# A change to a kernel

A Trainium2 kernel in raw Bass. Each change is traced through the code before it is run; then its result is given, and at the end why.

## The inputs

The reference program's inputs, by name, type and shape:

~~~text
x: float32 [64, 128, 128]
ctx_1024: float32 [64, 77, 128]
L0_attn_w_in: float32 [128, 128]
L0_attn_b_in: float32 [128]
L0_attn_conv_w: float32 [128, 128, 3]
L0_attn_conv_b: float32 [128]
L0_attn_A_log: float32 [128, 16]
L0_attn_D: float32 [128]
L0_attn_w_B: float32 [16, 128]
L0_attn_b_B: float32 [16]
L0_attn_w_C: float32 [16, 128]
L0_attn_b_C: float32 [16]
L0_attn_w_d1: float32 [8, 128]
L0_attn_b_d1: float32 [8]
L0_attn_w_d2: float32 [128, 8]
L0_attn_b_d2: float32 [128]
L0_attn_w_out: float32 [128, 128]
L0_attn_b_out: float32 [128]
L0_xattn_Wq: float32 [1024, 128]
L0_xattn_bq: float32 [1024]
L0_xattn_Wkv: float32 [2048, 128]
L0_xattn_bkv: float32 [2048]
L0_xattn_Wo: float32 [128, 1024]
L0_xattn_bo: float32 [128]
L0_ffn_w1: float32 [128, 512]
L0_ffn_b1: float32 [512]
L0_ffn_w2: float32 [512, 128]
L0_ffn_b2: float32 [128]
L1_attn_g1: float32 [128]
L1_attn_Wq: float32 [1024, 128]
L1_attn_Wkv: float32 [128, 128]
L1_attn_Wout: float32 [128, 1024]
L1_attn_g2: float32 [128]
L1_xattn_Wq: float32 [128, 128]
L1_xattn_bq: float32 [128]
L1_xattn_Wk: float32 [128, 128]
L1_xattn_bk: float32 [128]
L1_xattn_Wv: float32 [128, 128]
L1_xattn_bv: float32 [128]
L1_ffn_w1_w: float32 [512, 128]
L1_ffn_w1_s: float32 [512]
L1_ffn_w2_w: float32 [512, 128]
L1_ffn_w2_s: float32 [512]
L1_ffn_h1_w: float32 [512, 512]
L1_ffn_h1_s: float32 [512]
L1_ffn_h2_w: float32 [512, 512]
L1_ffn_h2_s: float32 [512]
L1_ffn_w3_w: float32 [128, 512]
L1_ffn_w3_s: float32 [128]
~~~

## The kernel

This version passes the check below. Parts that the changes do not touch are left out, as marked.

~~~python
from contextlib import ExitStack
import numpy as np
import concourse.bass as bass
from concourse import mybir
F32 = mybir.dt.float32
BF16 = mybir.dt.bfloat16
I32 = mybir.dt.int32
ALU = mybir.AluOpType
ACT = mybir.ActivationFunctionType
AX = mybir.AxisListType.X
BATCH, SEQ, C, CTX = 64, 128, 128, 77
TOK, CTOK = BATCH * SEQ, BATCH * CTX
# ... lines 13 to 17 left out
FC = FF // 128
class Track:
    def __init__(self, nc, ctx, name, steps):
        self.sem = ctx.enter_context(nc.semaphore(name))
        self.steps = steps.split()
        self.turn = 0
    def step(self, name):
        assert self.steps[self.turn] == name, (self.steps[self.turn], name)
        self.turn = (self.turn + 1) % len(self.steps)
        return self.sem, 1
    def at(self, name, r):
        return self.sem, len(self.steps) * r + self.steps.index(name) + 1
def begun(r):
    return not isinstance(r, int) or r >= 0
def at_columns(eng, first, n):
    return bass.ds(first if isinstance(first, int) else eng.snap(first), n)
def wait_all(eng, *marks):
    marks = [(sem, v if isinstance(v, int) else eng.snap(v)) for sem, v in marks]
    for sem, v in marks:
        eng.wait_ge(sem, v)
# ... lines 38 to 47 left out
def ssm_phase(nc, S, W):
    NB = 4
    G = BATCH // NB
    N = NB * SEQ
# ... lines 52 to 55 left out
    with ExitStack() as ctx:
        def sb(name, shape, dt=F32):
            return ctx.enter_context(nc.sbuf_tensor("a_" + name, shape, dt))
        def ps(name, shape=(128, 512), dt=F32):
            return ctx.enter_context(nc.psum_tensor("a_" + name, list(shape), dt))
        def tr(name, steps):
            return Track(nc, ctx, "a_" + name, steps)
        xf = sb("xf", [128, 2, N])
        xt = sb("xt", [128, 2, N])
        xo = sb("xo", [128, 2, N])
        small = sb("small", [128, 16, NB])
        f1 = sb("f1", [128, N])
        f2 = sb("f2", [128, N])
# ... lines 69 to 71 left out
        conv = sb("conv", [128, N])
# ... lines 73 to 85 left out
        t1 = sb("t1", [128, N])
        t2 = sb("t2", [128, N])
        t3 = sb("t3", [128, N])
        decay = [ps("decay0"), ps("decay1")]
        pc = [ps("pc0"), ps("pc1")]
        py = ps("py")
        pf = ps("pf")
# ... lines 93 to 95 left out
        load_t = ctx.enter_context(nc.semaphore("a_load_t"))
        store = ctx.enter_context(nc.semaphore("a_store"))
        stored_b = ctx.enter_context(nc.semaphore("a_stored_b"))
# ... lines 99 to 105 stand in the diff
        exp_t = tr("exp", "decay")
        pec = tr("pec", "c")
        pey = tr("pey", "y")
# ... lines 109 to 112 left out
        st = tr("st", "sq ln rstd sq2 ln2 rstd2")
        pet = tr("pet", "center var out var2")
        def b4(ap):
            return ap.rearrange("p (b l) -> p b l", b=NB)
        def over(ap):
            return ap.unsqueeze(2).to_broadcast([128, NB, SEQ])
        def unit(g, p, k, lag, main, tail):
            if k >= lag:
                return (g, p, k - lag, SLOTS * g + k - lag) if main else None
            return (g - 1, 1 - p, k - lag + SLOTS, SLOTS * g + k - lag) if tail else None
# ... lines 123 to 127 left out
        with nc.Block() as block:
# ... lines 129 to 162 left out
            def _(pool):
                gp = nc.gpsimd
# ... lines 165 to 187 left out
                def step(g, p, front, main, tail):
                    q = 1 - p
                    for k in range(SLOTS):
                        if main:
                            r = SLOTS * g + k
                            if k == 0:
                                pool.wait_ge(*gf.at("u", g))
                            pool.wait_ge(spread[k % 4], 16 * (4 * g + k // 4 + 1))
                            if begun(r - 4):
                                pool.wait_ge(*vs.at("scan", r - 4))
                            gp.tensor_tensor(bx[:, k % 4, :], bcopy[:, k % 4, :], drive_u[:, p, :],
                                             ALU.mult).then_inc(*bxt.step("bx"))
                        if tail and k == 4:
                            pool.wait_ge(*vt.at("y", g - 1))
                            gp.tensor_tensor(t1[:], t1[:], gate[:, q, :], ALU.mult).then_inc(*gt.step("gated"))
                        lead(front_pool, g, p, k, front)
# ... lines 204 to 207 left out
            def _(pe):
                mm = nc.tensor.matmul
                def sum_y(g, p, k, main, tail):
                    if u := unit(g, p, k, 4, main, tail):
                        gu, _, j, r = u
                        pe.wait_ge(*vs.at("prod", r))
                        if j == 0 and begun(gu - 1):
                            pe.wait_ge(*vt.at("y", gu - 1))
                        mm(py[:], S["ident"][:], prod[:, j % 4, :], start=j == 0, stop=j == SLOTS - 1
                           ).then_inc(*pey.step("y"))
                def step(g, p, front, main, tail):
                    q = 1 - p
                    for k in range(SLOTS):
                        if u := unit(g, p, k, 1, main, tail):
                            gu, pu, j, r = u
                            if j == 0:
                                pe.wait_ge(*gf.at("lo", gu))
                            if begun(r - 2):
                                pe.wait_ge(*vs.at("prod", r - 2))
                            mm(pc[j % 2][:], S["sel"][:, STATES + j, :], bc3[:, pu, :], start=True, stop=True
                               ).then_inc(*pec.step("c"))
                        sum_y(g, p, k, main, tail)
                        if tail:
                            tail_pe(k, g - 1, q)
                        lead(front_pe, g, p, k, front)
                def front_pe(k, g, q):
                    if k == 0:
                        pe.wait_ge(*vf.at("sum", g))
                        if begun(g - 1):
                            pe.wait_ge(*sf.at("relu", g - 1))
# ... lines 238 to 244 stand in the diff
                        pe.wait_ge(*sf.at("rstd", g))
                        mm(pf[:], W["w_in"], f1[:], start=True, stop=True).then_inc(*pef.step("h"))
                    if k == 6:
                        pe.wait_ge(*sf.at("h", g))
                        mm(b4(pf[:]), W["conv"][:, 0, :], hpad[:, :, 0:SEQ], start=True, stop=False)
                    if k == 7:
                        for t in (1, 2):
                            op = mm(b4(pf[:]), W["conv"][:, t, :], hpad[:, :, t:t + SEQ], start=False, stop=t == 2)
                        op.then_inc(*pef.step("conv"))
                    if k == 13:
                        pe.wait_ge(*gf.at("silu", g))
                        pe.wait_ge(*sf.at("e2", g))
                        pe.wait_ge(*sf.at("conv", g))
# ... lines 258 to 260 left out
                        mm(pf[:], S["w_delta"][:], hs[:, q, :], start=True, stop=True).then_inc(*pef.step("z"))
                def tail_pe(k, g, q):
                    if k == 6:
# ... lines 264 to 266 left out
                        mm(pt[:], S["center"][:], t1[:], start=True, stop=True).then_inc(*pet.step("center"))
                    if k == 7:
                        pe.wait_ge(*st.at("sq", g))
                        mm(pv[:], S["mean"][:], t2[:], start=True, stop=True).then_inc(*pet.step("var"))
                    if k == 10:
                        pe.wait_ge(*vt.at("norm", g))
                        pe.wait_ge(load_t, 16 * g + 16)
                        mm(pt[:], S["center2"][:], xt[:, q, :], start=True, stop=False)
                        mm(pt[:], S["cw_out"][:], t1[:], start=False, stop=True).then_inc(*pet.step("out"))
                    if k == 12:
# ... lines 277 to 279 left out
                        mm(pv[:], S["mean"][:], t2[:], start=True, stop=True).then_inc(*pet.step("var2"))
# ... lines 281 to 284 left out
            def _(act):
                A = nc.scalar.activation
                act.wait_ge(*zero.at("hpad", 0))
                nc.scalar.preload_act_table_set("natural_log_exp_and_others")
                def front_act(k, g, q):
                    if k == 1:
# ... lines 291 to 297 stand in the diff
                        act.wait_ge(*sf.at("lnv", g))
                        A(small[:, 3, :], small[:, 2, :], ACT.Exp, scale=-0.5).then_inc(*sf.step("rstd"))
                    if k == 5:
# ... lines 301 to 303 left out
                        for b in range(NB):
                            op = A(h0[:, b, :], b4(pf[:])[:, b, :], ACT.Identity, scale=small[:, 3, b:b + 1],
                                   bias=W["b_in"])
# ... lines 307 to 318 stand in the diff
                    if k == 11:
                        act.wait_ge(*gf.at("cz", g))
                        A(f1[:], zc[:], ACT.Exp, scale=-1.0).then_inc(*sf.step("e1"))
                        act.wait_ge(*sf.at("e1", g))
                        A(f1[:], f1[:], ACT.Ln, bias=1.0).then_inc(*sf.step("ln1"))
                        act.wait_ge(*sf.at("ln1", g))
                        A(f1[:], f1[:], ACT.Exp, scale=-1.0).then_inc(*sf.step("sg1"))
                    if k == 12:
                        act.wait_ge(*vf.at("clip", g))
                        A(sig[:], pf[:], ACT.Exp, scale=-1.0).then_inc(*sf.step("e2"))
                        act.wait_ge(*sf.at("e2", g))
                        A(sig[:], sig[:], ACT.Ln, bias=1.0).then_inc(*sf.step("ln2"))
                        act.wait_ge(*sf.at("ln2", g))
                        A(sig[:], sig[:], ACT.Exp, scale=-1.0).then_inc(*sf.step("sg2"))
                    if k == 13:
# ... lines 334 to 337 left out
                        A(bcf[:], pv[0:96, :], ACT.Identity, bias=W["b_bc"]).then_inc(*sf.step("bc"))
                        if begun(g - 2):
                            act.wait_ge(*pec.at("c", SLOTS * (g - 1) - 1))
                        A(bc3[:, q, :], pv[0:96, :], ACT.Identity, bias=W["b_bc"]).then_inc(*sf.step("hi"))
                    if k == 14:
                        act.wait_ge(*pef.at("z", g))
                        A(f2[:], pf[:], ACT.Abs, bias=S["b_delta"]).then_inc(*sf.step("absz"))
                        act.wait_ge(*sf.at("absz", g))
                        A(f2[:], f2[:], ACT.Exp, scale=-1.0).then_inc(*sf.step("ez"))
# ... lines 347 to 369 left out
                def step(g, p, front, main, tail):
                    for k in range(SLOTS):
# ... lines 372 to 383 left out
                        if main and k == 12:
# ... lines 385 to 387 left out
                            act.dma_start(xt[:, p, :], xin[:, here]).then_inc(load_t, 16)
# ... lines 389 to 400 left out
            def _(dve):
# ... lines 402 to 405 left out
                def front_dve(k, g, q):
                    if k == 0:
                        dve.wait_ge(load, 16 * g + 16)
                        V.tensor_reduce(small[:, 0, :], b4(xf[:, q, :]), AX, ALU.add).then_inc(*vf.step("sum"))
                    if k == 1:
                        dve.wait_ge(*pef.at("mean", g))
                        if begun(g - 1):
# ... lines 413 to 430 stand in the diff
                        dve.wait_ge(*pey.at("y", SLOTS * g + SLOTS - 1))
                        SC(out=t1[:], in0=hs[:, q, :], scalar=W["D"], in1=py[:], op0=ALU.mult, op1=ALU.add
                           ).then_inc(*vt.step("y"))
                    if k == 9:
                        dve.wait_ge(*st.at("rstd", g))
                        V.tensor_tensor(t1[:], pt[:], t3[:], ALU.mult).then_inc(*vt.step("norm"))
                    if k == 15:
# ... lines 438 to 440 left out
                        SC(out=xo[:, q, :], in0=pt[:], scalar=S["c_bout"], in1=t3[:], op0=ALU.add,
                           op1=ALU.mult).then_inc(*vt.step("out"))
                def step(g, p, front, main, tail):
                    for k in range(SLOTS):
                        if tail and k == 4:
                            tail_dve(k, g - 1, 1 - p)
                        if u := unit(g, p, k, 2, main, tail):
                            _, _, j, r = u
                            dve.wait_ge(*exp_t.at("decay", r))
                            dve.wait_ge(*bxt.at("bx", r))
                            V.tensor_tensor_scan(state[:, j % 2, :], decay[j % 2][:], bx[:, j % 4, :],
                                                 0.0, ALU.mult, ALU.add).then_inc(*vs.step("scan"))
                            dve.wait_ge(*vs.at("scan", r))
                            dve.wait_ge(*pec.at("c", r))
                            if begun(r - 4):
                                dve.wait_ge(*pey.at("y", r - 4))
                            V.tensor_tensor(prod[:, j % 4, :], state[:, j % 2, :], pc[j % 2][:], ALU.mult
                                            ).then_inc(*vs.step("prod"))
                        if tail and k != 4:
                            tail_dve(k, g - 1, 1 - p)
                        lead(front_dve, g, p, k, front)
# ... lines 462 to 464 left out
def prepare_phase(nc, S, W):
    with ExitStack() as ctx:
        def ps(name):
            return ctx.enter_context(nc.psum_tensor("p_" + name, [128, 512], F32))
# ... lines 469 to 534 left out
                V.tensor_scalar(cs3[:], S["center"], W["s3"], None, ALU.mult).then_inc(*vmade.step("cs3"))
# ... lines 536 to 567 left out
def cross_phase(nc, S, W):
    NB = 2
    G = BATCH // NB
    N = NB * SEQ
# ... lines 572 to 577 left out
    with ExitStack() as ctx:
        def sb(name, shape, dt=F32):
            return ctx.enter_context(nc.sbuf_tensor("b_" + name, shape, dt))
        def ps(name, width=512):
            return ctx.enter_context(nc.psum_tensor("b_" + name, [128, width], F32))
        def tr(name, steps):
            return Track(nc, ctx, "b_" + name, steps)
        xf = sb("xf", [128, 2, N])
        cf = sb("cf", [128, 2, NC])
        xt = sb("xt", [128, 2, N])
# ... lines 588 to 599 left out
        t1 = sb("t1", [128, N])
        t2 = sb("t2", [128, N])
# ... lines 602 to 605 left out
        py = ps("py")
# ... lines 607 to 610 left out
        load_t = ctx.enter_context(nc.semaphore("b_load_t"))
# ... lines 612 to 622 left out
        vsum = tr("vsum", "sum inv")
# ... lines 624 to 627 left out
        peo = tr("peo", "out var")
        so = tr("so", "sq ln rstd")
        vo = tr("vo", "sum out")
# ... lines 631 to 636 left out
        def unit(g, p, d, lag, main, tail):
            if d >= lag:
                return (g, p, d - lag, SLOTS * g + d - lag) if main else None
            return (g - 1, 1 - p, d - lag + SLOTS, SLOTS * g + d - lag) if tail else None
        with nc.Block() as block:
# ... lines 642 to 672 left out
            def _(pool):
                gp = nc.gpsimd
                gp.memset(ones[:], 1.0).then_inc(*one.step("ones"))
                pool.wait_ge(*one.at("ones", 0))
                def step(g, p, front, main, tail):
                    q = 1 - p
                    for d in range(SLOTS):
                        if u := unit(g, p, d, 0, main, tail):
                            _, _, j, r = u
                            pool.wait_ge(*vsum.at("inv", r))
                            if begun(r - 2):
                                pool.wait_ge(*pet.at("t", r - 2))
                            gp.tensor_tensor(heads(pn[:, j % 2, :]), heads(e[:, j % 2, :]), over(inv[:, j % 2, :], CTX),
                                             ALU.mult).then_inc(*pnt.step("n"))
                        if front and d == 1:
                            pool.wait_ge(load, 16 * g + 32)
                            if begun(g - 1):
                                pool.wait_ge(*pes.at("s", SLOTS * g - 1))
                            gp.tensor_tensor(xs[:, q, :], xf[:, q, :], ones[:], ALU.add).then_inc(*xst.step("x"))
# ... lines 692 to 820 left out
            def _(dve):
                V = nc.vector
                def step(g, p, front, main, tail):
                    q = 1 - p
                    for d in range(SLOTS):
                        if u := unit(g, p, d, 0, main, tail):
# ... lines 827 to 833 left out
                            V.tensor_tensor(e[:, j % 2, :].rearrange("p (i h k) -> p i h k", i=2, k=CTX), banks(pscore[:]),
                                            both.unsqueeze(3).to_broadcast([128, 2, QH, CTX]),
                                            ALU.subtract).then_inc(*vmax.step("sub"))
                        if u := unit(g, p, d, 2, main, tail):
                            gu, pu, j, r = u
                            b, c = j // 2, QH * (j % 2)
                            dve.wait_ge(*pea.at("a", r))
                            V.tensor_tensor(attn[:, pu, c:c + QH, SEQ * b:SEQ * (b + 1)],
                                            pattn[:].rearrange("p (i t) -> p i t", i=QH),
                                            over(W["bv"][:, c:c + QH], SEQ), ALU.add).then_inc(*vatt.step("attn"))
                        if tail and d == 2:
                            dve.wait_ge(*peo.at("out", g - 1))
                            dve.wait_ge(load_t, 16 * g)
                            V.scalar_tensor_tensor(out=t1[:], in0=pout[:, 0:N], scalar=S["c_bo"][:, 0:1], in1=xt[:, q, :],
                                                   op0=ALU.add, op1=ALU.add).then_inc(*vo.step("sum"))
                        if u := unit(g, p, d, 0, main, tail):
                            _, _, j, r = u
                            dve.wait_ge(*expt.at("e", r))
                            V.tensor_reduce(total[:, j % 2, :], heads(e[:, j % 2, :]), AX, ALU.add
                                            ).then_inc(*vsum.step("sum"))
                            dve.wait_ge(*vsum.at("sum", r))
                            V.reciprocal(inv[:, j % 2, :], total[:, j % 2, :]).then_inc(*vsum.step("inv"))
                        if tail and d == 3:
# ... lines 857 to 859 left out
                            V.tensor_tensor(xo[:, q, :], t1[:], t3[:], ALU.mult).then_inc(*vo.step("out"))
                drive(dve, G, step)
def gelu_phase(nc, S, W):
    NB = 4
    G = BATCH // NB
# ... lines 865 to 870 stand in the diff
            return ctx.enter_context(nc.sbuf_tensor("c_" + name, shape, dt))
        def ps(name):
            return ctx.enter_context(nc.psum_tensor("c_" + name, [128, 512], F32))
        def tr(name, steps):
            return Track(nc, ctx, "c_" + name, steps)
        xf = sb("xf", [128, 2, N])
        xt = sb("xt", [128, 2, N])
        xo = sb("xo", [128, 2, N])
        hb = sb("hb", [128, 2, N])
        left = sb("left", [128, 2, N])
        frac = sb("frac", [128, 4, N])
        gl = sb("gl", [128, 4, N])
        ones = sb("ones", [96, N], BF16)
        offset = sb("offset", [128, 1])
# ... lines 885 to 891 stand in the diff
        ph = [ps("ph0"), ps("ph1")]
        po = [ps("po0"), ps("po1")]
        pc = ps("pc")
        pv = ps("pv")
        pg = [ps("pg0"), ps("pg1")]
        load = ctx.enter_context(nc.semaphore("c_load"))
        load_t = ctx.enter_context(nc.semaphore("c_load_t"))
        store = ctx.enter_context(nc.semaphore("c_store"))
        set_up = tr("set_up", "left right offset ones")
# ... lines 901 to 908 stand in the diff
        pe2 = tr("pe2", "o")
        so = tr("so", "sq ln rstd")
        vo = tr("vo", "out")
        vobround = tr("vobround", "o")
        vsum = tr("vsum", "s")
        peo = tr("peo", "center var")
        def unit(g, k, lag, main, tail):
            if k >= lag:
                return (g, k - lag, FC * g + k - lag) if main else None
            return (g - 1, k - lag + FC, FC * g + k - lag) if tail else None
# ... lines 919 to 930 left out
        with nc.Block() as block:
            @block.sync
            def _(sp):
# ... lines 934 to 941 stand in the diff
                        if begun(g - 1):
                            wait_all(sp, peh.at("h", FC * g - 1), (load, 16 * g + 16))
                        else:
                            sp.wait_ge(load, 16 * g + 16)
                        sp.dma_start(xf[:, 1 - p, :], xres[:, ahead]).then_inc(load, 16)
                    if late:
                        done = at_columns(sp, (g - 2) * N, N)
                        sp.wait_ge(*vo.at("out", g - 2))
                        sp.dma_start(xres[:, done], xo[:, p, :]).then_inc(store, 16)
# ... lines 951 to 953 left out
            @block.gpsimd
            def _(pool):
# ... lines 956 to 971 stand in the diff
                                             ).then_inc(*padd.step("y"))
                drive3(pool, step)
            @block.tensor
            def _(pe):
                mm = nc.tensor.matmul
# ... lines 977 to 982 stand in the diff
                                pe.wait_ge(load, 16 * g + 16)
                            if begun(r - 2):
                                pe.wait_ge(*fixed.at("x", r - 2))
# ... lines 986 to 1005 stand in the diff
            def _(act):
                A = nc.scalar.activation
                nc.scalar.preload_act_table_set("gelu_and_others")
# ... lines 1009 to 1020 stand in the diff
                            act.wait_ge(*vfix.at("left", r))
                            if begun(r - 4):
                                act.wait_ge(*padd.at("y", r - 4))
                            A(gl[:, j, :], left[:, j % 2, :], ACT.Gelu, bias=at_left[:]).then_inc(*knots.step("left"))
                            if begun(r - 2):
# ... lines 1026 to 1035 stand in the diff
                            act.wait_ge(*so.at("ln", g - 2))
                            A(t3[:], t3[:], ACT.Exp, scale=-0.5).then_inc(*so.step("rstd"))
                            nc.scalar.preload_act_table_set("gelu_and_others")
                drive3(act, step)
            @block.vector
            def _(dve):
                V = nc.vector
                V.memset(at_left[:], -FINE).then_inc(*set_up.step("left"))
                V.memset(at_right[:], 0.25 - FINE).then_inc(*set_up.step("right"))
                V.memset(offset[:], FINE).then_inc(*set_up.step("offset"))
                V.memset(ones[:], 1.0).then_inc(*set_up.step("ones"))
                def step(g, p, main, tail, late):
# ... lines 1048 to 1088 stand in the diff
    G = BATCH // NB
    N = NB * SEQ
    SLOTS = 8
# ... lines 1092 to 1096 left out
    with ExitStack() as ctx:
        def sb(name, shape, dt=F32):
            return ctx.enter_context(nc.sbuf_tensor("d_" + name, shape, dt))
        def ps(name, width=512):
            return ctx.enter_context(nc.psum_tensor("d_" + name, [128, width], F32))
        def tr(name, steps):
            return Track(nc, ctx, "d_" + name, steps)
        xf = sb("xf", [128, 2, N])
        xt = sb("xt", [128, 2, N])
# ... lines 1106 to 1109 left out
        sq = sb("sq", [128, 2, 2 * N])
# ... lines 1111 to 1120 left out
        t1 = sb("t1", [128, N])
        t2 = sb("t2", [128, N])
# ... lines 1123 to 1130 left out
        load_t = ctx.enter_context(nc.semaphore("d_load_t"))
# ... lines 1132 to 1134 left out
        sf = tr("sf", "sq ln rstd")
        vf = tr("vf", "xn v")
# ... lines 1137 to 1148 left out
        peo = tr("peo", "out0 out1 var center var2")
        so = tr("so", "sq ln rstd sq2 ln2 rstd2")
        vo = tr("vo", "norm sum out")
# ... lines 1152 to 1154 left out
        def piece(table, g, p, k, front, main):
# ... lines 1156 to 1158 left out
            gu, pu = (g + 1, 1 - p) if ahead else (g, p)
# ... lines 1160 to 1168 left out
        with nc.Block() as block:
            @block.sync
            def _(sp):
                def step(g, p, front, main, tail):
                    q = 1 - p
                    if main:
                        here = at_columns(sp, g * N, N)
                        if begun(g - 1):
                            if begun(g - 2):
                                both = [(load_t, 16 * g), vo.at("sum", g - 2)]
                                wait_all(sp, *(both if p == 0 else reversed(both)))
                            else:
                                sp.wait_ge(load_t, 16 * g)
                        sp.dma_start(xt[:, p, :], xres[:, here]).then_inc(load_t, 16)
                    if front and not (isinstance(g, int) and g + 2 >= G):
                        ahead = at_columns(sp, (g + 2) * N, N)
                        if begun(g):
                            wait_all(sp, (load, 16 * g + 32), vf.at("xn", g))
                        else:
                            sp.wait_ge(load, 16)
                        sp.dma_start(xf[:, p, :], xres[:, ahead]).then_inc(load, 16)
                    if tail:
                        back = at_columns(sp, (g - 1) * N, N)
                        sp.wait_ge(*vo.at("out", g - 1))
                        sp.dma_start(xres[:, back], xo[:, q, :]).then_inc(store, 16)
# ... lines 1194 to 1197 left out
            def _(pool):
                gp = nc.gpsimd
# ... lines 1200 to 1206 left out
                def step(g, p, front, main, tail):
                    for j in range(UNITS):
                        if main:
                            r = UNITS * g + j
                            for odd in range(2):
                                pool.wait_ge(*ext.at(f"e{odd}", r))
                                half = pr[:, j % 2, odd, :].rearrange("p (i t) -> p i t", i=QP)
                                gp.tensor_tensor(half, half, keep[:].unsqueeze(1).to_broadcast([128, QP, SEQ]), ALU.mult
                                                 ).then_inc(*gmt.step(f"m{odd}"))
# ... lines 1216 to 1388 left out
            def _(dve):
                V = nc.vector
                SC = V.scalar_tensor_tensor
                def step(g, p, front, main, tail):
                    q = 1 - p
                    for k in range(SLOTS):
                        if u := piece(UNIT, g, p, k, front, main):
                            gu, pu, i, r, bank = u
# ... lines 1397 to 1415 left out
                        if u := piece(LENGTH, g, p, k, front, main):
                            gu, pu, i, r, bank = u
# ... lines 1418 to 1422 left out
                        if u := summed(g, p, k, main, tail):
                            gu, pu, j, r = u
# ... lines 1425 to 1436 left out
                            V.tensor_tensor(t1[:], t1[:], xt[:, q, :], ALU.add).then_inc(*vo.step("sum"))
# ... lines 1438 to 1443 left out
def single_phase(nc, S, W):
    NB = 4
    G = BATCH // NB
    N = NB * SEQ
    NC = NB * CTX
    xres = S["x"]
    with ExitStack() as ctx:
        def sb(name, shape, dt=F32):
            return ctx.enter_context(nc.sbuf_tensor("e_" + name, shape, dt))
        def ps(name):
            return ctx.enter_context(nc.psum_tensor("e_" + name, [128, 512], F32))
        def tr(name, steps):
            return Track(nc, ctx, "e_" + name, steps)
        xf = sb("xf", [128, 2, N])
        cf = sb("cf", [128, 2, NC])
        xt = sb("xt", [128, 2, N])
# ... lines 1460 to 1466 left out
        small = sb("small", [128, 3, NB])
        t1 = sb("t1", [128, N])
        t2 = sb("t2", [128, N])
# ... lines 1470 to 1475 left out
        po = ps("po")
# ... lines 1477 to 1479 left out
        load_t = ctx.enter_context(nc.semaphore("e_load_t"))
        store = ctx.enter_context(nc.semaphore("e_store"))
        pef = tr("pef", "q k v")
        sf = tr("sf", "q k")
        vf = tr("vf", "v")
# ... lines 1485 to 1488 left out
        peo = tr("peo", "out var")
        so = tr("so", "sq ln rstd")
        vo = tr("vo", "sum out")
# ... lines 1492 to 1571 left out
                def step(g, p, front, main, tail):
                    if main:
                        pool.wait_ge(*vm.at("inv", g))
                        if begun(g - 1):
                            pool.wait_ge(*pem.at("t", g - 1))
                        nc.gpsimd.tensor_tensor(heads(pn[:]), heads(e[:]), over(small[:, 2, :]), ALU.mult
                                                ).then_inc(*gm.step("n"))
# ... lines 1579 to 1583 left out
                def step(g, p, front, main, tail):
                    q = 1 - p
                    if tail:
                        act.wait_ge(*vo.at("sum", g - 1))
                        A(t2[:], t1[:], ACT.Square).then_inc(*so.step("sq"))
                    if main:
                        act.wait_ge(*vm.at("sub", g))
                        A(e[:], e[:], ACT.Exp, scale=C ** -0.5).then_inc(*sm.step("e"))
                    if front:
                        act.wait_ge(*pef.at("q", g + 1))
                        A(qt[:, q, :], pq[:], ACT.Identity, bias=W["xbq"]).then_inc(*sf.step("q"))
                        act.wait_ge(*pef.at("k", g + 1))
                        A(kt[:, q, :], pk[:, 0:NC], ACT.Identity, bias=W["xbk"]).then_inc(*sf.step("k"))
                    if tail:
                        act.wait_ge(*peo.at("var", g - 1))
                        A(t3[:], pv[:], ACT.Ln, bias=S["eps"]).then_inc(*so.step("ln"))
                        act.wait_ge(*so.at("ln", g - 1))
                        A(t3[:], t3[:], ACT.Exp, scale=-0.5).then_inc(*so.step("rstd"))
                    if main:
                        act.wait_ge(*pem.at("t", g))
                        A(pt_sb[:, p, :], ptr[0:CTX, :], ACT.Copy).then_inc(*sm.step("p"))
# ... lines 1605 to 1624 left out
                        V.tensor_tensor(heads(e[:]), scores, over(small[:, 0, :]), ALU.subtract).then_inc(*vm.step("sub"))
                        dve.wait_ge(*sm.at("e", g))
                        V.tensor_reduce(small[:, 1, :], heads(e[:]), AX, ALU.add).then_inc(*vm.step("sum"))
# ... lines 1628 to 1638 left out
def ffn_phase(nc, S, W):
    NB = 4
    G = BATCH // NB
    N = NB * SEQ
    SLOTS = 2 * FC
    xres = S["x"]
    with ExitStack() as ctx:
        def sb(name, shape, dt=F32):
            return ctx.enter_context(nc.sbuf_tensor("f_" + name, shape, dt))
        def ps(name):
            return ctx.enter_context(nc.psum_tensor("f_" + name, [128, 512], F32))
        def tr(name, steps):
            return Track(nc, ctx, "f_" + name, steps)
        xf = sb("xf", [128, 2, N])
        xt = sb("xt", [128, 2, N])
# ... lines 1654 to 1656 left out
        hb = sb("hb", [128, FC, N])
        hc = sb("hc", [128, FC, N])
        t1 = sb("t1", [128, N])
        t2 = sb("t2", [128, N])
# ... lines 1661 to 1663 left out
        po = ps("po")
# ... lines 1665 to 1668 left out
        load_t = ctx.enter_context(nc.semaphore("f_load_t"))
        store = ctx.enter_context(nc.semaphore("f_store"))
        pef = tr("pef", "ab")
        sf = tr("sf", "tanh")
        vf = tr("vf", "half prod")
        pem = tr("pem", "h")
        sm = tr("sm", "gelu")
        peo = tr("peo", "out var")
        so = tr("so", "sq ln rstd")
        vo = tr("vo", "sum out")
# ... lines 1679 to 1797 left out
                            V.tensor_tensor(t1[:], po[:], xt[:, q, :], ALU.add).then_inc(*vo.step("sum"))
# ... lines 1799 to 1805 left out
def setup_phase(nc, S, A, L):
    with ExitStack() as ctx:
# ... lines 1808 to 1813 left out
        po = ctx.enter_context(nc.psum_tensor("s_po", [128, 512], F32))
# ... lines 1815 to 1818 left out
        W = S["W"]
# ... lines 1820 to 1835 left out
                nc.tensor.matmul(po[:, 0:128], wo[:], S["center"][:], start=True, stop=True)
                nc.tensor.matmul(po[:, 128:129], S["center"][:], W["b_out"], start=True, stop=True
                                 ).then_inc(*made.step("p"))
# ... lines 1839 to 1869 left out
    at, out = 0, {}
# ... lines 1871 to 1877 left out
        def sb(name, shape, dt=F32):
            return ctx.enter_context(nc.sbuf_tensor(name, shape, dt))
        S, W = {}, {}
# ... lines 1881 to 1920 left out
def kernel(**inputs):
# ... lines 1922 to 1925 left out
    I = {k: _np.asarray(v) for k, v in inputs.items()}
# ... lines 1927 to 1941 left out
    wb = dict(wq=chunks(I["L0_xattn_Wq"]), bq=col(I["L0_xattn_bq"], PAIRS),
# ... lines 1943 to 1950 left out
              f1=I["L1_ffn_w1_w"].T, f2=I["L1_ffn_w2_w"].T, s1=col(I["L1_ffn_w1_s"], FC), s2=col(I["L1_ffn_w2_s"], FC),
# ... lines 1952 to 1956 left out
    center = one - f(1 / 128)
    consts = dict(ident=one, mean=_np.full((128, 128), 1 / 128, f), mean_all=_np.full((128, 128), 1 / 16384, f),
                  center=center, center2=2 * center, pair=_np.kron(_np.eye(2, dtype=f), _np.ones((64, 64), f)),
# ... lines 1960 to 1965 left out
    given, A = {}, {}
# ... lines 1967 to 1969 left out
        A[name] = nc.dram_tensor("in_" + name, a.shape, _mybir.dt.from_np(a.dtype), kind="ExternalInput").ap()
# ... lines 1971 to 1974 left out
~~~

## The check

Each version is built for the chip and then run in the instruction-level simulator with its race detector on. The run must end, and the outputs must be finite and agree with the reference within bounds. A version can fail by a data race, a semaphore race, a deadlock, NaN or inf, wrong values, a read of memory that it has not written, or a refusal by the build. The simulator fills memory that was never written with NaN and refuses most reads of bytes that still belong to an earlier tile.

## Change 1, to the kernel above

~~~diff
--- before.py
+++ after.py
@@ -99,7 +99,7 @@
         spread = [ctx.enter_context(nc.semaphore(f"a_spread{i}")) for i in range(4)]
         zero = tr("zero", "hpad")
         dzero = tr("dzero", "decay0 decay1")
-        vf = tr("vf", "sum sub ssum csum csub cssum clip")
+        vf = tr("vf", "sum sub csub clip")
         sf = tr("sf", "sq lnv rstd h conv csq clnv crstd e1 ln1 sg1 e2 ln2 sg2 bc hi absz ez lz relu mid")
         pef = tr("pef", "mean var h conv bc z")
         gf = tr("gf", "cz silu gate r1 lo delta u")
@@ -238,7 +238,7 @@
                         mm(pf[:, 0:NB], S["mean_all"][:], small[:, 0, :], start=True, stop=True
                            ).then_inc(*pef.step("mean"))
                     if k == 3:
-                        pe.wait_ge(*vf.at("ssum", g))
+                        pe.wait_ge(*sf.at("sq", g))
                         mm(pf[:, 0:NB], S["mean_all"][:], small[:, 1, :], start=True, stop=True
                            ).then_inc(*pef.step("var"))
                     if k == 5:
@@ -291,7 +291,9 @@
                         act.wait_ge(*vf.at("sub", g))
                         if begun(g - 1):
                             act.wait_ge(*gf.at("delta", g - 1))
-                        A(f2[:], f1[:], ACT.Square).then_inc(*sf.step("sq"))
+                        for b in range(NB):
+                            op = A(b4(f2[:])[:, b, :], b4(f1[:])[:, b, :], ACT.Square, accum_out=small[:, 1, b:b + 1])
+                        op.then_inc(*sf.step("sq"))
                     if k == 3:
                         act.wait_ge(*pef.at("var", g))
                         A(small[:, 2, :], pf[:, 0:NB], ACT.Ln, bias=S["eps"]).then_inc(*sf.step("lnv"))
@@ -307,12 +309,17 @@
                         op.then_inc(*sf.step("h"))
                     if k == 7:
                         act.wait_ge(*pef.at("conv", g))
-                        A(conv[:], pf[:], ACT.Identity, bias=W["conv_b"]).then_inc(*sf.step("conv"))
+                        for b in range(NB):
+                            op = A(b4(conv[:])[:, b, :], b4(pf[:])[:, b, :], ACT.Identity, bias=W["conv_b"],
+                                   accum_out=small[:, 4, b:b + 1])
+                        op.then_inc(*sf.step("conv"))
                     if k == 9:
                         act.wait_ge(*vf.at("csub", g))
-                        A(f2[:], f1[:], ACT.Square).then_inc(*sf.step("csq"))
+                        for b in range(NB):
+                            op = A(b4(f2[:])[:, b, :], b4(f1[:])[:, b, :], ACT.Square, accum_out=small[:, 5, b:b + 1])
+                        op.then_inc(*sf.step("csq"))
                     if k == 10:
-                        act.wait_ge(*vf.at("cssum", g))
+                        act.wait_ge(*sf.at("csq", g))
                         A(small[:, 6, :], small[:, 5, :], ACT.Ln, scale=1.0 / SEQ, bias=S["eps"]).then_inc(*sf.step("clnv"))
                         act.wait_ge(*sf.at("clnv", g))
                         A(small[:, 7, :], small[:, 6, :], ACT.Exp, scale=-0.5).then_inc(*sf.step("crstd"))
@@ -413,18 +420,11 @@
                             dve.wait_ge(*gf.at("silu", g - 1))
                         V.tensor_tensor(b4(f1[:]), b4(xf[:, q, :]), over(pf[:, 0:NB]), ALU.subtract
                                         ).then_inc(*vf.step("sub"))
-                    if k == 2:
-                        dve.wait_ge(*sf.at("sq", g))
-                        V.tensor_reduce(small[:, 1, :], b4(f2[:]), AX, ALU.add).then_inc(*vf.step("ssum"))
                     if k == 9:
                         dve.wait_ge(*sf.at("conv", g))
-                        V.tensor_reduce(small[:, 4, :], b4(conv[:]), AX, ALU.add).then_inc(*vf.step("csum"))
-                        dve.wait_ge(*vf.at("csum", g))
                         SC(out=b4(f1[:]), in0=over(small[:, 4, :]), scalar=-1.0 / SEQ, in1=b4(conv[:]),
                            op0=ALU.mult, op1=ALU.add).then_inc(*vf.step("csub"))
                     if k == 10:
-                        dve.wait_ge(*sf.at("csq", g))
-                        V.tensor_reduce(small[:, 5, :], b4(f2[:]), AX, ALU.add).then_inc(*vf.step("cssum"))
                         V.tensor_scalar(b4(pf[:]), h0, -40.0, None, ALU.max).then_inc(*vf.step("clip"))
                 def tail_dve(k, g, q):
                     if k == 4:
@@ -865,6 +865,8 @@
     N = NB * SEQ
     FINE = 1.5 * 2 ** 23 / 256
     KNOTS = 64
+    QUARTERS = 1.5 * 2 ** 23 / 64
+    QUARTERS_BITS = 0x48400000
     xres = S["x"]
     with ExitStack() as ctx:
         def sb(name, shape, dt=F32):
@@ -885,7 +887,6 @@
         y = sb("y", [128, 2, N])
         at_left = sb("at_left", [128, 1])
         at_right = sb("at_right", [128, 1])
-        ob = sb("ob", [128, N])
         t1 = sb("t1", [128, N])
         t2 = sb("t2", [128, N])
         t3 = sb("t3", [128, N])
@@ -901,8 +902,7 @@
         peh = tr("peh", "h")
         knots = tr("knots", "left right")
         fixed = tr("fixed", "x")
-        vfix = tr("vfix", "left")
-        pfrac = tr("pfrac", "f")
+        vfix = tr("vfix", "left f")
         vslope = tr("vslope", "d t")
         padd = tr("padd", "y")
         vround = tr("vround", "y")
@@ -934,8 +934,8 @@
                 def step(g, p, main, tail, late):
                     if tail:
                         back = at_columns(sp, (g - 1) * N, N)
-                        if begun(g - 2):
-                            sp.wait_ge(*vsum.at("s", g - 2))
+                        if begun(g - 3):
+                            sp.wait_ge(*vsum.at("s", g - 3))
                         sp.dma_start(xt[:, 1 - p, :], xres[:, back]).then_inc(load_t, 16)
                     if main and not (isinstance(g, int) and g + 1 >= G):
                         ahead = at_columns(sp, (g + 1) * N, N)
@@ -956,16 +956,11 @@
                 gp = nc.gpsimd
                 def step(g, p, main, tail, late):
                     for k in range(FC):
-                        if u := unit(g, k, 1, main, tail):
-                            _, j, r = u
-                            pool.wait_ge(*vfix.at("left", r))
-                            if begun(r - 4):
-                                pool.wait_ge(*padd.at("y", r - 4))
-                            gp.tensor_tensor(frac[:, j, :], hb[:, j % 2, :], left[:, j % 2, :], ALU.subtract
-                                             ).then_inc(*pfrac.step("f"))
-                        if u := unit(g, k, 2, main, tail):
+                        if u := unit(g, k, 3, main, tail):
                             _, j, r = u
                             pool.wait_ge(*vslope.at("t", r))
+                            if begun(r - 1):
+                                pool.wait_ge(*vround.at("y", r - 1))
                             if begun(r - 2):
                                 pool.wait_ge(*pe2.at("o", r - 2))
                             gp.tensor_tensor(y[:, j % 2, :], frac[:, j, :], gl[:, j, :], ALU.add
@@ -977,6 +972,11 @@
                 pe.wait_ge(*set_up.at("ones", 0))
                 def step(g, p, main, tail, late):
                     for k in range(FC):
+                        if late and k == 1:
+                            pe.wait_ge(*vsum.at("s", g - 2))
+                            if begun(g - 3):
+                                pe.wait_ge(*vo.at("out", g - 3))
+                            mm(pc[:], S["center"], t1[:], start=True, stop=True).then_inc(*peo.step("center"))
                         if u := unit(g, k, 0, main, tail):
                             _, j, r = u
                             if j == 0:
@@ -986,20 +986,15 @@
                             mm(ph[j % 2][:], W["w1"][:, 128 * j:128 * (j + 1)], xf[:, p, :], start=True, stop=False)
                             mm(ph[j % 2][:], S["b1"][:, 128 * j:128 * (j + 1)], ones[:], start=False, stop=True
                                ).then_inc(*peh.step("h"))
-                        if late and k == 0:
-                            pe.wait_ge(*vsum.at("s", g - 2))
-                            pe.wait_ge(vo.sem, g - 2) if begun(g - 3) else None
-                            mm(pc[:], S["center"], t1[:], start=True, stop=True).then_inc(*peo.step("center"))
                         if late and k == 1:
                             pe.wait_ge(*so.at("sq", g - 2))
                             mm(pv[:], S["mean"], t2[:], start=True, stop=True).then_inc(*peo.step("var"))
-                        if u := unit(g, k, 3, main, tail):
+                        if u := unit(g, k, 4, main, tail):
                             gu, j, r = u
-                            pu = p if k >= 3 else 1 - p
                             pe.wait_ge(*vround.at("y", r))
                             if j == 0 and begun(gu - 2):
-                                pe.wait_ge(*vobround.at("o", gu - 2))
-                            mm(po[pu][:], W["w2"][:, 128 * j:128 * (j + 1)], y[:, j % 2, :], start=j == 0,
+                                pe.wait_ge(*vsum.at("s", gu - 2))
+                            mm(po[1 - p][:], W["w2"][:, 128 * j:128 * (j + 1)], y[:, j % 2, :], start=j == 0,
                                stop=j == FC - 1).then_inc(*pe2.step("o"))
                 drive3(pe, step)
             @block.scalar
@@ -1009,12 +1004,14 @@
                 act.wait_ge(*set_up.at("offset", 0))
                 def step(g, p, main, tail, late):
                     for k in range(FC):
+                        if late and k == 1:
+                            act.wait_ge(*peo.at("center", g - 2))
+                            A(t2[:], pc[:], ACT.Square).then_inc(*so.step("sq"))
                         if u := unit(g, k, 0, main, tail):
                             _, j, r = u
                             act.wait_ge(*peh.at("h", r))
                             if begun(r - 2):
-                                act.wait_ge(*pfrac.at("f", r - 2))
-                                act.wait_ge(*vfix.at("left", r - 2))
+                                act.wait_ge(*vfix.at("f", r - 2))
                             A(hb[:, j % 2, :], ph[j % 2][:], ACT.Identity, bias=offset[:]).then_inc(*fixed.step("x"))
                         if u := unit(g, k, 1, main, tail):
                             _, j, r = u
@@ -1026,10 +1023,7 @@
                                 act.wait_ge(*vslope.at("t", r - 2))
                             A(pg[j % 2][:], left[:, j % 2, :], ACT.Gelu, bias=at_right[:]
                               ).then_inc(*knots.step("right"))
-                        if late and k == 0:
-                            act.wait_ge(*peo.at("center", g - 2))
-                            A(t2[:], pc[:], ACT.Square).then_inc(*so.step("sq"))
-                        if late and k == 2:
+                        if late and k == 1:
                             nc.scalar.preload_act_table_set("natural_log_exp_and_others")
                             act.wait_ge(*peo.at("var", g - 2))
                             A(t3[:], pv[:], ACT.Ln, bias=S["eps"]).then_inc(*so.step("ln"))
@@ -1048,41 +1042,45 @@
                     for k in range(FC):
                         if u := unit(g, k, 3, main, tail):
                             _, j, r = u
-                            dve.wait_ge(*padd.at("y", r))
-                            V.tensor_scalar(y[:, j % 2, :], y[:, j % 2, :], FINE, FINE, ALU.add, ALU.subtract
-                                            ).then_inc(*vround.step("y"))
-                        if u := unit(g, k, 2, main, tail):
-                            _, j, r = u
                             dve.wait_ge(*knots.at("right", r))
                             V.tensor_tensor(pg[j % 2][:], pg[j % 2][:], gl[:, j, :], ALU.subtract
                                             ).then_inc(*vslope.step("d"))
-                            dve.wait_ge(*pfrac.at("f", r))
+                            dve.wait_ge(*vfix.at("f", r))
                             dve.wait_ge(*vslope.at("d", r))
-                            V.scalar_tensor_tensor(out=frac[:, j, :], in0=frac[:, j, :], scalar=4.0,
-                                                   in1=pg[j % 2][:], op0=ALU.mult, op1=ALU.mult
+                            V.scalar_tensor_tensor(out=frac[:, j, :], in0=frac[:, j, :], scalar=QUARTERS,
+                                                   in1=pg[j % 2][:], op0=ALU.subtract, op1=ALU.mult
                                                    ).then_inc(*vslope.step("t"))
-                        if u := unit(g, k, 0, main, tail):
+                        if late and k == 0:
+                            dve.wait_ge(*pe2.at("o", FC * (g - 1) - 1))
+                            V.tensor_scalar(po[p][:], po[p][:], W["b2"], FINE, ALU.add, ALU.add
+                                            ).then_inc(*vobround.step("o"))
+                            dve.wait_ge(*vobround.at("o", g - 2))
+                            dve.wait_ge(load_t, 16 * (g - 1))
+                            if begun(g - 3):
+                                dve.wait_ge(*peo.at("center", g - 3))
+                            V.scalar_tensor_tensor(out=t1[:], in0=po[p][:], scalar=FINE, in1=xt[:, p, :],
+                                                   op0=ALU.subtract, op1=ALU.add).then_inc(*vsum.step("s"))
+                        if u := unit(g, k, 1, main, tail):
                             _, j, r = u
                             dve.wait_ge(*fixed.at("x", r))
                             if begun(r - 2):
                                 dve.wait_ge(*knots.at("right", r - 2))
                             V.tensor_scalar(left[:, j % 2, :].bitcast(I32), hb[:, j % 2, :].bitcast(I32), -KNOTS, None,
                                             ALU.bitwise_and).then_inc(*vfix.step("left"))
+                            if begun(r - 4):
+                                dve.wait_ge(*padd.at("y", r - 4))
+                            V.tensor_scalar(frac[:, j, :].bitcast(I32), hb[:, j % 2, :].bitcast(I32), KNOTS - 1,
+                                            QUARTERS_BITS, ALU.bitwise_and, ALU.bitwise_or).then_inc(*vfix.step("f"))
+                        if u := unit(g, k, 4, main, tail):
+                            _, j, r = u
+                            dve.wait_ge(*padd.at("y", r))
+                            V.tensor_scalar(y[:, j % 2, :], y[:, j % 2, :], FINE, FINE, ALU.add, ALU.subtract
+                                            ).then_inc(*vround.step("y"))
                         if late and k == 3:
                             dve.wait_ge(*so.at("rstd", g - 2))
                             if begun(g - 3):
                                 dve.wait_ge(store, 16 * (g - 2))
                             V.tensor_tensor(xo[:, p, :], pc[:], t3[:], ALU.mult).then_inc(*vo.step("out"))
-                        if tail and k == 3:
-                            dve.wait_ge(*pe2.at("o", FC * g - 1))
-                            V.tensor_scalar(ob[:], po[1 - p][:], W["b2"], FINE, ALU.add, ALU.add
-                                            ).then_inc(*vobround.step("o"))
-                            dve.wait_ge(*vobround.at("o", g - 1))
-                            dve.wait_ge(load_t, 16 * g)
-                            if begun(g - 2):
-                                dve.wait_ge(*peo.at("center", g - 2))
-                            V.scalar_tensor_tensor(out=t1[:], in0=ob[:], scalar=FINE, in1=xt[:, 1 - p, :],
-                                                   op0=ALU.subtract, op1=ALU.add).then_inc(*vsum.step("s"))
                 drive3(dve, step)
 def causal_phase(nc, S, W):
     NB = 2
~~~

### Trace

1. Hunks in order.
 - 99: `vf` in the ssm phase shrinks to "sum sub csub clip".
 - 238: the PE "var" matmul waits on `sf` "sq" instead of `vf` "ssum".
 - 291, 307: the Square, conv and second Square activations become four per-batch activations with `accum_out` in `small` rows 1, 4 and 5. "clnv" waits on `sf` "csq".
 - 413: three DVE reductions and their waits go.
 - 865, 885: constants `QUARTERS` and `QUARTERS_BITS` are new, and the `ob` buffer goes.
 - 901: `vfix` becomes "left f", and `pfrac` goes.
 - 934: the `xt` load waits on `vsum` of g-3 instead of g-2.
 - 956: Pool drops the frac step, and `padd` moves to lag 3 with a `vround` r-1 wait.
 - 977, 986: PE "center" moves to k 1, the w2 matmul moves to lag 4, bank `po[1 - p]`.
 - 1009, 1026: ACT waits on `vfix` "f", and Square and Ln/Exp move to k 1.
 - 1048: DVE is reordered. frac is made by bit operations, and the output sum works in place in `po[p]` at late k 0.

2. ssm counts. DVE issues sum (k 0), sub (k 1), csub (k 9), clip (k 10), which is the new `vf` order. Printed waits name only sum, sub, csub and clip. No printed line still asks for "ssum", "csum" or "cssum".

3. ssm statistics. `small[:, 1, b:b + 1]` is written by four ACT instructions, and the last carries `op.then_inc(*sf.step("sq"))`. ScalarE is strict FIFO, so the last completion covers the four. PE then reads row 1 after `sf.at("sq", g)`. Does dropping "ssum" unprotect `pf[:, 0:NB]`, which DVE "sub" reads? ACT waited `vf.at("sub", g)` before "sq", so PE inherits it. Overwriting row 1 in group g waits on sub(g), which waited for mean(g), issued after var(g-1) on PE, whose matmuls finish in order. This closes.

4. Rows 4 and 5. csub waits `sf` "conv", then reads row 4 and `conv`. csq waits csub, and Ln waits `sf.at("csq", g)` before row 5. Row 4 of the next group comes after csq(g), which waited csub(g). clip writes `pf` after csub's conv wait on the same engine, and conv was its reader. `f2` has lost its DVE readers, and ACT keeps `gf` "delta" g-1. The sums have the old meaning: row 1 meets `mean_all`, row 5 meets `1.0 / SEQ`. Nothing open.

5. Fraction arithmetic. FINE is 49152, with a last bit of 1/256. `-KNOTS` clears six bits, so left is a multiple of 1/4. 0x48400000 has exponent field 144 and half mantissa: 1.5 * 2^17 = 196608, which equals QUARTERS, with last bit 1/64. OR-ing six bits in and subtracting QUARTERS gives low6/64, exactly 4 * low6/256, the old `frac * 4.0`. The Trainium skill's page on DVE scalar operands says raw-bit mode passes immediates as 32-bit patterns. The value is also exactly representable in fp32. This closes.

6. Operands of the in-place sum. `po[p]` is fp32 PSUM, and DVE may write 4-byte elements there. The second operation has one PSUM tensor input and `xt` from SBUF. The "t" step reads frac from SBUF and `pg` from PSUM. All are legal.

7. Pipeline order. The index j reaches exactly 4 `frac` slots and late uses k 3, so FC is 4. Use absolute iteration K = 4g + k. DVE in K runs slope(K-3), late sum, left/f(K-1), vround(K-4). ACT runs x(K), knots(K-1). Pool runs padd(K-3), PE h(K) and o(K-4).
 Is padd(r) waiting on vround(r-1) a cycle? Both slope(r) and vround(r-1) are in DVE iteration r+3, and vround(r-1) needs padd(r-1), which needs vround(r-2) in iteration r+2. It ends backward. f(r) at r+1 waits padd(r-4), whose vround(r-5) is at r-1. x(r) waits f(r-2) at r-1. knots(r-1) right waits t(r-3), in DVE iteration r. No cycle.

8. Buffers. `hb[j % 2]` is guarded by `vfix.at("f", r - 2)`, after both readings. `left` is guarded by knots "right" r-2. `frac` and `gl` are guarded by padd r-4. `y` is guarded by `pe2` o r-2, which followed vround r-2.

9. Late chain at step g. DVE k 0 waits `pe2.at("o", FC * (g - 1) - 1)`, which is PE iteration 4g-1. It sums into `t1` after center g-3. PE k 1 waits that sum and `vo` out g-3, and writes `pc`. ACT squares, PE issues h and then var, and ACT takes Ln and Exp and reloads the gelu set before the next knots. `peo` order is center, var. `so` order is sq, ln, rstd. `t3` and `pc` are guarded by the `vo` wait.
 Bank check: group g-2 was accumulated in step g-1 as `po[1 - (1 - p)]` = `po[p]`, the bank DVE uses. Reuse waits `vsum` s of gu-2. Good.

10. The `xt` load. Step g issues the load of group g-1 into `xt[:, 1 - p, :]` after `vsum.at("s", g - 3)`. The slot's previous holder is group g-3, so the overwrite itself is safe. What about the semaphore? All loads increment `load_t` by 16, and DVE waits `dve.wait_ge(load_t, 16 * (g - 1))` for groups 0 to g-2.
 Before the change, load g-1 was issued only after s(g-2), which itself had waited for load g-2 to finish. One load was in flight at a time.

11. First trips after the change. At step 1 `begun(-2)` is false, so load 0 goes without a wait. At step 2 `begun(-1)` is false, so load 1 goes without one too. Between them sp waits only on `peh` and `load`, neither of which follows load 0 of `xt`. At step 2 DVE waits `load_t >= 16` meaning load 0, while load 1 may already add to the count.
 Step 3: load 2 waits s(0), which waited 16, and says nothing of load 1. Middle trip g = 8: load of group 7 waits s(5), which waited 96 (groups 0 to 5). The load of group 6 may still run. DVE's wait for 112 can then be met partly by group 7's increments.

12. Could another printed wait restore the order? The sp "late" store of step g-1 waits `vo.at("out", g - 3)`, which covers loads up to g-3 only. The `xf` branch waits `load`, a different semaphore, and does so explicitly for the previous load even beside `peh.at("h", FC * g - 1)`.
 Sharing the sp queue does not help. The Trainium skill's DMA page states that completion is not FIFO per issuing engine, and that two DMAs in flight on one semaphore can satisfy a wait before the earlier has landed. The suspicion stands.

13. Stores: out(g-2) waits `store` 16 * (g - 2) before the next store is released, so `store` stays at one in flight.

14. Weighing. The ssm edits, bit arithmetic, pipeline and banks close. The `load_t` wait can be met by increments of either of two outstanding loads, from the first trips and on every schedule that the code permits. A stale read of `xt` would be the consequence, but the ambiguous wait is met first. The forecast is a semaphore race on `c_load_t`.

Verdict before the run: it fails with a semaphore race (chance of passing: 10 in 100).

### Result

The version failed with a semaphore race.

~~~text
SemaphoreRace: DVE (I-7512) waits for semaphore $155 c_load_t >= 16, which can be met by SP (I-6429) (incremented it to 16) and also by SP (I-6433) (incremented it to 32): on hardware the wait may pass after either.
~~~

## Trying a fix

Steps 10 and 11 found it: SP I-6429 and I-6433 are loads 0 and 1 of `xt`, and DVE I-7512 waits for 16 on `c_load_t`. A repair can make each load follow the previous load's increments while keeping the new `vsum` wait of g-3.

~~~diff
--- before.py
+++ after.py
@@ -936,5 +936,7 @@
                         back = at_columns(sp, (g - 1) * N, N)
                         if begun(g - 3):
-                            sp.wait_ge(*vsum.at("s", g - 3))
+                            wait_all(sp, vsum.at("s", g - 3), (load_t, 16 * (g - 1)))
+                        elif begun(g - 2):
+                            sp.wait_ge(load_t, 16 * (g - 1))
                         sp.dma_start(xt[:, 1 - p, :], xres[:, back]).then_inc(load_t, 16)
                     if main and not (isinstance(g, int) and g + 1 >= G):
~~~

Before load g-1, groups 0 to g-2 have added 16 * (g - 1), the count that DVE awaits, so later increments follow the counted ones. Step 2 waits 16; step 1 needs no wait. No cycle arises, since SP waits only for an issued DMA. The extra snapped value on SP is the small risk: phase d holds similar pairs. A fault hidden behind this race, such as the accumulator outputs or the rounding, weighs more. Chance of passing: 88 in 100.

The patched version passed the check.

The run confirms that waiting for the earlier `xt` loads cures the race; a chip was not tried. The wait on s(g-3) stays, so the earlier slot release survives, and only the overlap of two `xt` loads is given up. The forecast's "SP waits only for an issued DMA" holds for the added mark alone: the same `wait_all` also waits for `vsum`. The worry about accumulator outputs or rounding did not come true.

## Why change 1 failed

The rule is in the message and in the Trainium skill's DMA page: two in-flight DMAs sharing a semaphore can fill each other's count, measured on trn2 as stale reads. Before the change `if begun(g - 2):` waited for s(g-2), which itself waits for load g-2, so one load was in flight. The wait on s(g-3) covers loads up to g-3 only, so load g-1 can be in flight together with load g-2. A chip could then read stale `xt`; none was run.

The trace in hindsight. Steps 10 and 11 decided it, and step 12 closed the escape through queue order. The middle trip recounts: at g = 8, s(5) waited 96 while the DVE asks for 112. Step 7 inferred an FC of 4 from the slot counts and the use of k 3, since FF stands in lines left out; the fault does not rest on that. How `drive3` calls the steps is not printed either: the counts in steps 10 and 11 and in the fix take one step per group in order, which the message's 16 and 32 bear out for the first two loads. The failing run settled the `load_t` doubt only. That the ssm, fraction, pipeline and bank steps close is consistent with the patched version, which differs from the failing one only in the load guard.

To carry over. When a DMA is issued earlier because its buffer slot is free, check separately each wait on its semaphore that does not count it: its increments must be ordered after that wait or after the increments that the wait counts, since a wait that protects the slot need not give that order.
